# A change to a kernel

A Trainium2 kernel in raw Bass. Each change is traced through the code before it is run; then its result is given, and at the end why.

## The inputs

The reference program's inputs, by name, type and shape:

~~~text
x: float32 [8, 256, 128]
ctx_1024: float32 [8, 512, 128]
mask_BxS2_ff1: float32 [8, 512]
mask_BxS2_bf1: bool [8, 512]
L0_xattn_Wq: float32 [128, 128]
L0_xattn_bq: float32 [128]
L0_xattn_Wk: float32 [128, 128]
L0_xattn_bk: float32 [128]
L0_xattn_Wv: float32 [128, 128]
L0_xattn_bv: float32 [128]
L0_xattn_Wo: float32 [128, 128]
L0_xattn_bo: float32 [128]
L0_xattn_g0: float32 [128]
L0_xattn_b0: float32 [128]
L0_xattn_g1: float32 [128]
L0_xattn_b1: float32 [128]
L0_ffn_wqkv: float32 [2, 128, 1536]
L0_ffn_q_scale: float32 [2, 64]
L0_ffn_k_scale: float32 [2, 64]
L0_ffn_wo: float32 [2, 512, 128]
L0_ffn_ln_g: float32 [2, 128]
L0_ffn_ln_b: float32 [2, 128]
L0_ffn_w1: float32 [2, 128, 682]
L0_ffn_b1: float32 [2, 682]
L0_ffn_w2: float32 [2, 341, 128]
L0_ffn_b2: float32 [2, 128]
L1_xattn_Wq: float32 [128, 128]
L1_xattn_bq: float32 [128]
L1_xattn_Wk: float32 [128, 128]
L1_xattn_bk: float32 [128]
L1_xattn_Wv: float32 [128, 128]
L1_xattn_bv: float32 [128]
L1_xattn_Wo: float32 [128, 128]
L1_xattn_bo: float32 [128]
L1_ffn_sg: float32 [352, 128]
L1_ffn_su: float32 [352, 128]
L1_ffn_sd: float32 [128, 352]
L1_ffn_rg: float32 [7, 352, 128]
L1_ffn_ru: float32 [7, 352, 128]
L1_ffn_rd: float32 [7, 128, 352]
L1_ffn_wr: float32 [7, 128]
L1_ffn_rb: float32 [7]
L2_xattn_router_w: float32 [1, 128]
L2_xattn_q_w: float32 [128, 128]
L2_xattn_kv_w: float32 [256, 128]
L2_xattn_out_w: float32 [128, 128]
L2_ffn_Wr: float32 [128, 8]
L2_ffn_Wg: float32 [8, 128, 256]
L2_ffn_Wu: float32 [8, 128, 256]
L2_ffn_Wd: float32 [8, 256, 128]
L2_ffn_Sg: float32 [128, 256]
L2_ffn_Su: float32 [128, 256]
L2_ffn_Sd: float32 [256, 128]
L3_xattn_Wq: float32 [128, 1024]
L3_xattn_bq: float32 [1024]
L3_xattn_Wk: float32 [128, 1024]
L3_xattn_bk: float32 [1024]
L3_xattn_Wv: float32 [128, 1024]
L3_xattn_bv: float32 [1024]
L3_xattn_Wo: float32 [1024, 128]
L3_xattn_bo: float32 [128]
L3_ffn_ln1_w: float32 [128]
L3_ffn_ln1_b: float32 [128]
L3_ffn_ln2_w: float32 [128]
L3_ffn_ln2_b: float32 [128]
L3_ffn_conv_w: float32 [128, 1, 3]
L3_ffn_attn_w: float32 [128, 384]
L3_ffn_proj_w: float32 [128, 128]
L3_ffn_router_w: float32 [128, 4]
L3_ffn_expert_wv: float32 [4, 128, 1024]
L3_ffn_expert_proj: float32 [4, 512, 128]
~~~

## The kernel

This version passes the check below. Parts that the changes do not touch are left out, as marked.

~~~python
from contextlib import ExitStack
import concourse.bass as bass
from concourse import mybir
ds = bass.ds
F32 = mybir.dt.float32
BF16 = mybir.dt.bfloat16
I32 = mybir.dt.int32
U8 = mybir.dt.uint8
ALU = mybir.AluOpType
ACT = mybir.ActivationFunctionType
AX_X = mybir.AxisListType.X
AX_XY = mybir.AxisListType.XY
P = 128
B = 8
S = 256
SK = 512
C = 128
TOK = B * S
TILES = TOK // P
QT = S // P
KT = SK // P
GROUP = 512
GROUPS = TOK // GROUP
GT = GROUP // P
L0_HEADS, L0F_HEADS, L1_HEADS, L2_HEADS, L3_HEADS, L3F_HEADS = 8, 8, 16, 16, 16, 16
WIDE = 64
L0F_HID = 341
L1F_EXPERTS, L1F_HID = 7, 352
L2F_EXPERTS, L2F_HID = 8, 256
L3F_EXPERTS, L3F_HID = 4, 512
# ... lines 31 to 36 stand in the diff
CHUNKS_L0F = L0F_HEADS * WIDE // P
def pieces(n):
    return [(a, min(P, n - a)) for a in range(0, n, P)]
XW = {
    "L0x": [("wq", C), ("wq_plain", C), ("wk", C), ("wv", C), ("wo", C), ("bq", 1), ("bk", 1), ("bq_row", C), ("bv_row", C),
            ("bo_row", C), ("g0_row", C), ("b0_row", C), ("g1_row", C), ("b1_row", C), ("g0", 1), ("b0", 1)],
    "L1x": [("wq", C), ("wk", C), ("wv", C), ("wo", C), ("bq", 1), ("bk", 1), ("bv_row", C), ("bo_row", C)],
    "L2x": [("wq", C), ("wk", C), ("wv", C), ("wo", C), ("router_wide", P), ("l2_ropeq", QT * C),
            ("l2_ropek", SK), ("own_head", L2_HEADS // 2), ("lane", 1), ("earlier", QT * S)],
    "L3x": [("wq", CHUNKS_L3 * C), ("wk", CHUNKS_L3 * C), ("wv", CHUNKS_L3 * C), ("wo", CHUNKS_L3 * C),
            ("bq", CHUNKS_L3), ("bk", CHUNKS_L3), ("bv", CHUNKS_L3), ("bo_row", C)],
}
FW = {
    "L0f": [(n + str(d), c) for d in (0, 1) for n, c in (
        ("wqkv", 3 * CHUNKS_L0F * C), ("wo", CHUNKS_L0F * C), ("w1", 2 * L0F_HID), ("w2", 3 * C), ("qs_row", WIDE),
        ("ks_row", WIDE), ("g", 1), ("b", 1), ("b1", 6), ("b2_row", C))]
           + [("band", QT * S), ("xq_cos", QT * WIDE), ("xq_sin", QT * WIDE),
              ("xk_cos", QT * WIDE), ("xk_sin", QT * WIDE)],
    "L1f": [("experts", L1F_EXPERTS * (2 * L1F_HID + 3 * C)), ("gate", L1F_HID), ("up", L1F_HID), ("down", 3 * C),
            ("router", L1F_EXPERTS), ("rb_row", L1F_EXPERTS)],
    "L2f": [("experts", L2F_EXPERTS * (2 * L2F_HID + 2 * C)), ("gate", L2F_HID), ("up", L2F_HID), ("down", 2 * C),
            ("router", L2F_EXPERTS)],
    "L3f": [("experts", L3F_EXPERTS * (2 * L3F_HID + 4 * C)), ("wq", C), ("wqr", C), ("wk", C),
            ("wkr", C), ("wv", C), ("wo", C), ("conv", 3), ("g1", 1), ("b1", 1), ("g2", 1), ("b2", 1), ("g2_row", C),
            ("b2_row", C), ("router", L3F_EXPERTS), ("causal", QT * S), ("l3f_cos", 2 * S), ("l3f_sin", 2 * S)],
}
CW = [("ident", P), ("before", 64), ("above", P), ("full", TILES), ("order", 48), ("home", 2 * TILES)]
def most_tiles(experts, keep):
    return (keep * TOK + experts * (P - 1)) // P
def width(table):
    return sum(n for _, n in table)
def views(tile, table):
    out, at = {}, 0
    for name, n in table:
        out[name] = tile[:, at:at + n]
        at += n
    return out
def row(ap, *counts):
    for _ in counts:
        ap = ap.unsqueeze(1)
    return ap.broadcast_to([P, *counts, ap.shape[-1]])
def each(ap, n):
    return ap.unsqueeze(len(ap.shape)).broadcast_to([*ap.shape, n])
class Steps:
    def __init__(self, eng, sem, base=0):
        self.eng, self.sem, self.base, self.n = eng, sem, base, 0
    def done(self, ins):
        ins.then_inc(self.sem, 1)
        self.n += 1
        self.eng.wait_ge(self.sem, self.base + self.n)
class Memory:
    def __init__(self, nc, ctx):
        def sb(name, shape, dt=F32):
            return ctx.enter_context(nc.sbuf_tensor(name, shape, dt))
        self.x = sb("x", [P, TILES, C])
        self.xn = sb("xn", [P, TILES, C])
        self.h = sb("h", [P, TILES, C])
        self.o = sb("o", [P, TILES, C])
        self.hT = sb("hT", [P, TOK])
        self.ctxT = sb("ctxT", [P, B * SK])
# ... lines 97 to 127 left out
    def hold_wide(self, nc, ctx, tag):
        def sb(name, shape, dt=F32):
            return ctx.enter_context(nc.sbuf_tensor(f"{tag}_{name}", shape, dt))
# ... lines 131 to 141 left out
        self.total = sb("total", [P, 16, 2])
        self.inverse = sb("inverse", [P, 16, 2])
        self.o_now = sb("o_now", [P, C])
        q = self.qT[:, :, :].rearrange("p c n -> p (c n)")
        self.qk = q[:, 0:SK + S]
        self.qk_rest = q[:, SK + S:2 * (SK + S)]
        self.qk_part = sb("qk_part", [P, 3, SK + S], BF16)
        self.v_narrow = sb("v_narrow", [P, 2, KT, C])
        self.kS = self.kT[:, :, :].rearrange("p c n -> p (c n)").bitcast(BF16).rearrange(
            "p (two c n) -> p two c n", two=2, n=SK)
        self.qS = self.v[:, :, :].rearrange("p c n -> p (c n)").bitcast(BF16).rearrange(
            "p (two h n) -> p two h n", two=2, n=S)
        self.allowed = self.ctx_now[:, 0:QT * S // 2].bitcast(BF16).rearrange("p (t k) -> p t k", t=QT)
        self.pS = ps("pS", [P, 2, 1024])
        self.pT = ps("pT", [P, 2, 512])
        self.pO = ps("pO", [P, 2, 2, P])
        self.pG = ps("pG", [P, 512])
        self.banks = self.pS[:, :, :].rearrange("p a (b n) -> p (a b) n", b=2)
    def hold_routed(self, nc, ctx, tag, experts, keep):
        def sb(name, shape, dt=F32):
            return ctx.enter_context(nc.sbuf_tensor(f"{tag}_{name}", shape, dt))
        def ps(name, shape):
            return ctx.enter_context(nc.psum_tensor(f"{tag}_{name}", shape, F32))
        self.staged = sb("staged", [P, keep, TILES, ROW])
        self.arrived = sb("arrived", [P, RING, ROW])
        self.tokT = sb("tokens_turned", [P, 2, P])
        self.fired = sb("fired", [P, 2, 512])
        self.hid = sb("hidden", [P, 2, 512])
        self.hidT = sb("hidden_turned", [P, 2, 512])
        self.leaving = sb("leaving", [P, RING, C])
        self.back = sb("back", [P, keep, TILES, C])
        self.gated = sb("gated", [P, 2, 512])
        self.shared = sb("shared", [P, 2, 512])
        self.chosen = sb("chosen", [P, keep, TILES, experts])
        self.part = sb("part", [P, keep, TILES, experts])
        self.share = sb("share", [P, keep, TILES])
        self.slot = sb("slot", [P, keep, TILES], I32)
        self.member = sb("member", [P, TILES + 1, experts], BF16)
        self.filled = sb("filled", [P, experts, TILES])
        self.tiles_of = sb("tiles_of", [P, experts])
        self.first_parts = sb("first_parts", [P, experts, experts])
        self.first = sb("first", [P, experts])
        self.last = sb("last", [1, experts])
        self.passed = sb("passed", [1, most_tiles(experts, keep), experts])
        self.owner = sb("owner", [1, most_tiles(experts, keep)])
        self.table = sb("table", [1, most_tiles(experts, keep)], I32)
        self.pS = ps("pS", [P, 2, 1024])
        self.pT = ps("pT", [P, 2, 512])
        self.pO = ps("pO", [P, 512])
        self.pG = ps("pG", [P, 512])
        self.banks = self.pS[:, :, :].rearrange("p a (b n) -> p (a b) n", b=2)
    def hold_local(self, nc, ctx, tag):
        def sb(name, shape, dt=F32):
            return ctx.enter_context(nc.sbuf_tensor(f"{tag}_{name}", shape, dt))
        def ps(name, shape):
            return ctx.enter_context(nc.psum_tensor(f"{tag}_{name}", shape, F32))
        self.qT = sb("qT", [P, 2, CHUNKS_L0F, S])
        self.kT = sb("kT", [P, 2, CHUNKS_L0F, S])
        self.v = sb("v", [P, 3, QT, L0F_HEADS * WIDE])
        self.prob = sb("prob", [P, 3, 2, 3 * P])
        self.probT = sb("probT", [P, 2, 2, 3 * P])
        self.oT = sb("o_turned", [P, 2, CHUNKS_L0F, S])
# ... lines 204 to 209 stand in the diff
        self.inverse = sb("inverse", [P, 3, 2, QT])
        self.pS = ps("pS", [P, 2, 512])
        self.pT = ps("pT", [P, 2, 512])
        self.pO = ps("pO", [P, 512])
        self.pG = ps("pG", [P, 3, 512])
    def hold_chosen(self, nc, ctx, tag):
        def sb(name, shape, dt=F32):
            return ctx.enter_context(nc.sbuf_tensor(f"{tag}_{name}", shape, dt))
        def ps(name, shape):
            return ctx.enter_context(nc.psum_tensor(f"{tag}_{name}", shape, F32))
        pairs = L2_HEADS // 2
        self.kT = sb("kT", [P, 2, SK])
        self.q_block = sb("q_block", [P, 2, pairs // 2, 2 * L2_CAP])
        self.v = sb("v", [P, 2, KT, C])
        self.prob = sb("prob", [P, 2, 2, SK])
        self.probT = sb("probT", [P, 2, 2, SK])
        self.top = sb("row_top", [P, 2, 2])
        self.total = sb("row_total", [P, 2, pairs])
        self.inverse = sb("inverse", [P, pairs])
        self.o_pair = sb("o_pair", [P, 2, C])
        self.pS = ps("pS", [P, 4, SK])
        self.pT = ps("pT", [P, 2, 512])
        self.pO = ps("pO", [P, 512])
        self.pG = ps("pG", [P, 512])
    def hold_pairs(self, nc, ctx, tag):
        def sb(name, shape, dt=F32):
            return ctx.enter_context(nc.sbuf_tensor(f"{tag}_{name}", shape, dt))
        def ps(name, shape):
            return ctx.enter_context(nc.psum_tensor(f"{tag}_{name}", shape, F32))
        self.kT = sb("kT", [P, 3, SK])
        self.qT = sb("qT", [P, 3, S])
        self.v = sb("v", [P, 5, KT, P])
        self.prob = sb("prob", [P, 2, 2, QT, SK])
        self.probT = sb("probT", [P, 2, 2, KT, S])
        self.oT = sb("o_turned", [P, 2, CHUNKS_L3, S])
        self.mask_now = sb("mask_now", [P, 2, SK])
        self.top = sb("row_top", [P, 2, 2, QT])
        self.total = sb("row_total", [P, 2, 2, QT])
        self.inverse = sb("inverse", [P, 2, 2, QT])
        self.pS = ps("pS", [P, 4, SK])
        self.pT = ps("pT", [P, 2, 512])
        self.pO = ps("pO", [P, 512])
        self.pG = ps("pG", [P, 512])
    def hold_causal(self, nc, ctx, tag):
        def sb(name, shape, dt=F32):
            return ctx.enter_context(nc.sbuf_tensor(f"{tag}_{name}", shape, dt))
        def ps(name, shape):
            return ctx.enter_context(nc.psum_tensor(f"{tag}_{name}", shape, F32))
        quads = L3F_HEADS // 4
        self.kqS = sb("stacks", [P, 3, L3F_HEADS // 2, 2, S], BF16)
        self.prob = sb("prob_by_key", [P, 3, 3, 4 * P])
        self.v = sb("value_ones", [P, 2, QT, L3F_HEADS, C // L3F_HEADS + 1])
        self.top = sb("row_top", [P, 3, 8])
        self.top_part = sb("top_part", [P, 3, 16], BF16)
        self.top_earlier = sb("top_earlier", [P, 4])
        self.top_row = sb("top_row", [8, 3, S], BF16)
        self.inverse = sb("inverse", [P, QT, L3F_HEADS])
        self.qk = sb("qk_flat", [P, 2 * S])
        self.qk_rest = sb("qk_rest", [P, 2 * S])
        self.qk_part = sb("qk_part", [P, 2, 6, S], BF16)
# ... lines 270 to 277 left out
        def sb(name, shape, dt=F32):
            return ctx.enter_context(nc.sbuf_tensor(f"{tag}_{name}", shape, dt))
# ... lines 280 to 303 left out
    def sem(self, name):
        s = self.nc.alloc_semaphore(f"{self.name}_{name}")
        self.sems.append(s)
        return s
# ... lines 308 to 317 left out
class Normalization:
    def __init__(self, ph, tag=""):
        self.measured = ph.sem(tag + "measured")
        self.varied = ph.sem(tag + "varied")
        self.rooted = ph.sem(tag + "rooted")
        self.inverted = ph.sem(tag + "inverted")
# ... lines 324 to 326 left out
    def act(self, act, m, n, src, dst):
        act.wait_ge(self.varied, n)
        act.activation(m.std[:, :], m.var[:, :], ACT.Sqrt).then_inc(self.rooted, 1)
# ... lines 330 to 347 left out
    def rescale(self, dve, m, n, src, dst, eps):
        dve.tensor_scalar(m.var[:, :], m.moments[:, :, 1], eps, None, ALU.add).then_inc(self.varied, 1)
        dve.wait_ge(self.rooted, n)
        dve.reciprocal(m.rstd[:, :], m.std[:, :]).then_inc(self.inverted, 1)
        dve.wait_ge(self.inverted, n)
# ... lines 353 to 407 left out
def prepare(nc, m, name, mask=None):
    with Phase(nc, name + "_prepare") as ph:
        norm = Normalization(ph)
# ... lines 411 to 421 left out
        def _(dve):
            norm.dve(dve, m, 1, m.x, m.xn, 1e-5)
            if mask is not None:
                dve.wait_ge(loaded, 16)
                split_mask(Steps(dve, steps), dve, m)
# ... lines 427 to 430 left out
        def _(act):
            norm.act(act, m, 1, m.x, m.xn)
# ... lines 433 to 436 left out
        def _(pe):
            for g in (0, 2, 1, 3):
                pe.wait_ge(norm.low if g < 2 else norm.high, g % 2 + 1)
# ... lines 440 to 584 left out
def cross_phase(nc, m, name, w, heads, lag, lead, values_at, warm=0, with_q=False, mask=False, fetch=None):
    dh = C // heads
    scale = 1.0 / float(C if with_q else dh) ** 0.5
    with Phase(nc, name) as ph:
# ... lines 589 to 733 left out
        def _(dve):
            dve.memset(m.kS[:, 0, :, :], 1.0).then_inc(a.constant, 1)
            for j in a.slots:
# ... lines 737 to 771 left out
                if back is not None:
                    b, t = back
                    dve.wait_ge(a.o_turned, QT * b + t + 1)
                    dve.reciprocal(m.inverse[:, t, :], sums()[:, :, dh]).then_inc(a.o_inverted, 1)
# ... lines 776 to 807 left out
def l0_xattn_finish(nc, m, w):
    with Phase(nc, "L0x_finish") as ph:
        turned, copied, projected, biased = (ph.sem(n) for n in ("turned", "copied", "projected", "biased"))
        low_scaled, high_scaled, summed, scaled, kept = (ph.sem(n) for n in (
            "low_scaled", "high_scaled", "summed", "scaled", "kept"))
# ... lines 813 to 817 left out
        def _(dve):
# ... lines 819 to 824 left out
            for i, g in enumerate(order):
# ... lines 826 to 834 left out
                dve.scalar_tensor_tensor(out=wide(out), in0=wide(out), scalar=0.0, in1=wide(here),
                                         op0=ALU.max, op1=ALU.add).then_inc(summed, 1)
                dve.wait_ge(summed, i + 1)
# ... lines 838 to 892 left out
def xattn_finish(nc, m, name, w, x, bias=True):
    with Phase(nc, name + "_finish") as ph:
        steps, turned, copied, projected = (ph.sem(n) for n in ("steps", "turned", "copied", "projected"))
        @ph.block.vector
        def _(dve):
            st = Steps(dve, steps)
# ... lines 899 to 920 left out
def key_mask_phase(nc, m, name, mask):
    n = B * SK // P
    with Phase(nc, name + "_mask") as ph:
# ... lines 924 to 945 left out
        def _(dve):
            st = Steps(dve, steps)
# ... lines 948 to 950 left out
            st.done(dve.reciprocal(m.mask_rest[:, 0, :], m.mask_in[:, :]))
# ... lines 952 to 955 left out
def moe_phase(nc, m, name, x, experts, sizes, func, biases, row_bias=None, residual=None):
# ... lines 957 to 959 left out
    with Phase(nc, name) as ph:
# ... lines 961 to 1004 left out
        def _(dve):
            st = Steps(dve, biased)
# ... lines 1007 to 1032 left out
class Dispatch:
# ... lines 1034 to 1066 left out
    def rank_dve(self, dve, m, st):
# ... lines 1068 to 1073 left out
        if self.softmax:
# ... lines 1075 to 1078 left out
            st.done(dve.reciprocal(m.rstd[:, :], m.var[:, :]))
            st.done(dve.tensor_tensor(p, p, each(m.rstd[:, :], E), ALU.mult))
        other = p.unsqueeze(2).broadcast_to([P, TILES, E, E])
        before = m.k["before"].rearrange("p (e f) -> p e f", f=8)[:, 0:E, 0:E].unsqueeze(1).broadcast_to([P, TILES, E, E])
# ... lines 1083 to 1088 left out
        for k in range(self.keep):
            last = dve.tensor_scalar(m.chosen[:, k], rank, float(k), None, ALU.is_equal)
        st.done(last)
    def share_dve(self, dve, m, st):
# ... lines 1093 to 1098 left out
        st.done(dve.reciprocal(m.rstd[:, :], m.sum[:, :]))
        st.done(dve.tensor_tensor(m.staged[:, :, :, SHARE], m.share[:, :, :],
                                  m.rstd[:, :].unsqueeze(1).broadcast_to([P, self.keep, TILES]), ALU.mult))
    def place_dve(self, dve, m, st):
# ... lines 1103 to 1106 left out
        before = m.k["before"].rearrange("p (e f) -> p e f", f=8)[:, 0:E, 0:E]
# ... lines 1108 to 1110 left out
        st.done(dve.scalar_tensor_tensor(out=place, in0=row(m.first[:, :], TILES), scalar=float(P),
# ... lines 1112 to 1118 left out
    def list_dve(self, dve, m, st, tiles):
# ... lines 1120 to 1124 left out
        dve.tensor_scalar(m.table[:, :], m.owner[:, :], E - 1.0, float(self.stride), ALU.min,
# ... lines 1126 to 1133 left out
def routed_phase(nc, m, name, mail, w, src, hidden, bias=None, softmax=True, eps=None, shared=False, residual=None, fetch=None):
# ... lines 1135 to 1149 left out
    with Phase(nc, name) as ph:
# ... lines 1151 to 1178 left out
        def _(pool):
            pool.tensor_copy(m.staged[:, :, :, ID].bitcast(I32),
# ... lines 1181 to 1189 left out
            for j in range(J):
                pool.wait_ge(answered, j + 1)
                pool.indirect_dma_start(
                    out=mail.answer[:, :],
                    out_offset=bass.IndirectOffsetOnAxis(ap=m.arrived[:, j % RING, ID:SHARE].bitcast(I32), axis=0),
# ... lines 1195 to 1290 left out
        def _(dve):
# ... lines 1292 to 1320 left out
            st = Steps(dve, route.steps)
# ... lines 1322 to 1356 left out
def affine_phase(nc, m, name, src, dst, scale, shift, back=False, columns=None):
    with Phase(nc, name) as ph:
        steps, turned, copied = ph.sem("steps"), ph.sem("turned"), ph.sem("copied")
        norm = Normalization(ph)
# ... lines 1361 to 1363 left out
        def _(dve):
            st = Steps(dve, steps)
# ... lines 1366 to 1368 left out
            norm.dve(dve, m, 1, src, dst, 1e-5)
            if scale is not None:
                norm.scale_dve(dve, m, 1, st, dst[:, :, :], scale, shift)
# ... lines 1372 to 1379 left out
        def _(act):
            if back:
                turn_out_act(act, m, flat, turned, copied)
            norm.act(act, m, 1, src, dst)
            for g in (0, 2):
                act.wait_ge(turned, first + g + 1)
                if columns is None:
                    act.activation(m.hT[:, g * 512:(g + 1) * 512], m.banks[:, g, :], ACT.Copy)
                else:
                    act.activation(m.hT[:, g * 512:(g + 1) * 512], m.banks[:, g, :], ACT.Identity,
                                   scale=columns[0], bias=columns[1])
        @ph.block.tensor
        def _(pe):
            if back:
                turn_pe(pe, m, m.hT[:, :].rearrange("p (t c) -> p t c", c=P), turned)
            if scale is None:
                norm.wait(pe, 1)
            else:
                pe.wait_ge(steps, 2)
            turn_pe(pe, m, dst, turned)
def shift_phase(nc, m, name, y, w=None, turn_cos=None, turn_sin=None):
    half = C // 2
    with Phase(nc, name) as ph:
        turned, cleared = ph.sem("turned"), ph.sem("cleared")
        shifted = m.hT[half:C, :].rearrange("p (b s) -> p b s", s=S)
        @ph.block.gpsimd
        def _(pool):
            pool.memset(shifted[:, :, 0:1], 0.0).then_inc(cleared, 1)
            pool.wait_ge(cleared, 1)
            if w is not None:
                for n, (scale, cos, sin) in enumerate(((w["qs_row"], "xq_cos", "xq_sin"),
                                                       (w["ks_row"], "xk_cos", "xk_sin"))):
                    c = w[cos].rearrange("p (t d) -> p t d", d=WIDE)
                    s = w[sin].rearrange("p (t d) -> p t d", d=WIDE)
                    at = slice(2 * n, 2 * n + 2)
                    h = WIDE // 2
                    pool.tensor_tensor(turn_cos[:, at, :], c, row(scale, QT), ALU.mult)
                    pool.tensor_tensor(turn_sin[:, at, 0:h], s[:, :, 0:h], row(scale[:, h:WIDE], QT), ALU.mult)
                    pool.tensor_tensor(turn_sin[:, at, h:WIDE], s[:, :, h:WIDE], row(scale[:, 0:h], QT), ALU.mult)
        @ph.block.tensor
        def _(pe):
            turn_pe(pe, m, y, turned)
        def move(g, copy):
            bank = m.banks[:, g, :].rearrange("p (b s) -> p b s", s=S)
            copy(m.hT[0:half, g * 512:(g + 1) * 512], m.banks[0:half, g, :])
            copy(shifted[:, 2 * g:2 * g + 2, 1:S], bank[half:C, :, 0:S - 1])
        @ph.block.scalar
        def _(act):
            for g in (0, 2):
                act.wait_ge(turned, g + 1)
                move(g, lambda dst, src: act.activation(dst, src, ACT.Copy))
        @ph.block.vector
        def _(dve):
            for g in (1, 3):
                dve.wait_ge(turned, g + 1)
                move(g, lambda dst, src: dve.tensor_copy(dst, src))
class Bands:
    START = 2
    def __init__(self, ph):
        self.count = B * CHUNKS_L0F
        self.slots = range(-13, self.count + 8)
# ... lines 1441 to 1447 stand in the diff
        self.taken_q, self.taken_k = ph.sem("taken_q"), ph.sem("taken_k")
        self.made_v, self.taken_v = ph.sem("made_v"), ph.sem("taken_v")
        self.scored, self.topped, self.exped = ph.sem("scored"), ph.sem("topped"), ph.sem("exped")
        self.reversed, self.normed = ph.sem("reversed"), ph.sem("normed")
        self.turned, self.first_copied, self.second_copied = (ph.sem(n) for n in ("turned", "first_copied", "second_copied"))
        self.weighed, self.weighed_out = ph.sem("weighed"), ph.sem("weighed_out")
        self.projected, self.added = ph.sem("projected"), ph.sem("added")
    def is_pair(self, u):
        return 0 <= u < self.count
    def where(self, u):
        return divmod(u, CHUNKS_L0F)
    def tile_at(self, slot, firsts):
        for t, first in enumerate(firsts):
            b, late = divmod(slot - first, CHUNKS_L0F)
            if late == 0 and 0 <= b < B:
                return b, t
        return None
def local_phase(nc, m, name, w, y, turn_cos, turn_sin, fetch=None):
    CH, W = CHUNKS_L0F, CHUNKS_L0F * P
    h = WIDE // 2
    MAKE, ROTATE, MEASURE, JOIN = (-13, -12), (-12, -11), (-10, -9), (-10, -9)
    INVERT, DIVIDE, TURN, VALUE, OUT = (-8,), (-7, -6), (-3, -2), (-3, -2), (8, 11)
    with Phase(nc, name) as ph:
        a = Bands(ph)
        fetch_sync(ph, fetch)
        nth = lambda b, t: QT * b + t + 1
        bankq, bankk, bankv = (m.pG[:, n, :] for n in range(3))
        rotating = [wide(r).rearrange("p (t a n) -> p t a n", t=QT, n=W) for r in (m.h, m.o, m.sel)]
        swapped = m.key_mask[:, :].bitcast(F32).rearrange("p (t a n) -> p t a n", t=QT, n=W)
        first, second = slice(0, P), slice(P + WIDE, 3 * P)
        prob = lambda u: m.prob[:, u % 3, :, :]
        probT = lambda u, i: m.probT[:, u % 2, i, :]
        band = (w["band"][:, 0:P], w["band"][:, S + WIDE:2 * S])
        def by_head(ap):
            return ap.rearrange("p a (h d) -> p a h d", d=WIDE)
        @ph.block.gpsimd
        def _(pool):
            pool.memset(m.prob[:, :, :, P:P + WIDE].rearrange("p u i n -> p (u i) n"), 0.0).then_inc(a.blanked, 1)
            for j in a.slots:
                at = a.tile_at(j, ROTATE)
                if at is not None and at[0] >= a.START:
                    b, t = at
                    pool.wait_ge(a.taken_raw, nth(b, t))
                    pool.wait_ge(a.summed, nth(b - 1, t))
                    raw = m.raw[:, t].rearrange("p a n -> p (a n)")
                    pool.tensor_tensor(m.squares[:, t, :], raw, raw, ALU.mult).then_inc(a.squared, 1)
                at = a.tile_at(j, JOIN)
                if at is not None:
                    b, t = at
                    pool.wait_ge(a.rotated, nth(b, t))
                    here = rotating[b % 3][:, t]
                    pool.tensor_tensor(here, here, swapped[:, t], ALU.add).then_inc(a.joined, 1)
                u = j - 1
                if a.is_pair(u):
                    pool.wait_ge(a.reversed, u + 1)
                    pool.tensor_tensor(prob(u)[:, :, first], prob(u)[:, :, first],
                                       each(m.inverse[:, u % 3, :, 0], P), ALU.mult)
                    pool.tensor_tensor(prob(u)[:, :, second], prob(u)[:, :, second],
                                       each(m.inverse[:, u % 3, :, 1], P + WIDE), ALU.mult).then_inc(a.normed, 1)
                at = a.tile_at(j, DIVIDE)
                if at is not None:
                    b, t = at
                    pool.wait_ge(a.inverted, b + 1)
                    pool.wait_ge(a.joined, nth(b, t))
                    heads = rotating[b % 3][:, t].rearrange("p a (h d) -> p (a h) d", d=WIDE)
                    pool.tensor_tensor(heads, heads, each(m.inv_norm[:, t, :], WIDE), ALU.mult).then_inc(a.divided, 1)
        @ph.block.tensor
        def _(pe):
# ... lines 1516 to 1536 left out
            for j in a.slots:
                if a.is_pair(j):
                    b, c = a.where(j)
                    if c == 0:
                        pe.wait_ge(a.taken_q, nth(b, 1))
                        pe.wait_ge(a.taken_k, nth(b, 1))
# ... lines 1543 to 1545 left out
                at = a.tile_at(j, MAKE)
                if at is not None:
# ... lines 1548 to 1554 left out
                    free_qk = ((a.taken_raw, nth(b, t)),)
                at = a.tile_at(j, TURN)
                if at is not None:
# ... lines 1558 to 1560 left out
                    pe.wait_ge(a.divided, nth(b, t))
# ... lines 1562 to 1566 left out
                    free_qk = ((a.taken_q, nth(b, t)), (a.taken_k, nth(b, t)))
# ... lines 1568 to 1578 left out
                at = a.tile_at(j, VALUE)
                if at is not None:
# ... lines 1581 to 1585 left out
                    free_v = (a.taken_v, nth(b, t))
                at = a.tile_at(j, OUT)
                if at is not None:
                    b, t = at
                    pe.wait_ge(*free_v)
                    pe.wait_ge(a.weighed_out, CH * (b + 1))
                    for c in range(CH):
                        last = pe.matmul(bankv[:, 0:C], m.oT[:, b % 2, c, t * P:(t + 1) * P],
                                         w["wo"][:, c * C:(c + 1) * C], start=c == 0, stop=c == CH - 1)
                    last.then_inc(a.projected, 1)
                    free_v = (a.added, nth(b, t))
                u = j - 3
                if a.is_pair(u):
                    b, c = a.where(u)
                    pe.wait_ge(a.first_copied, u + 1)
                    pe.wait_ge(a.second_copied, u + 1)
                    pe.wait_ge(a.taken_v, nth(b, 1))
                    if u > 0:
                        pe.wait_ge(a.weighed_out, u)
                    weigh(u)
        @ph.block.scalar
        def _(act):
            for j in a.slots:
                u = j - 3
                if a.is_pair(u):
                    act.wait_ge(a.turned, u + 1)
                    if u >= 2:
                        act.wait_ge(a.weighed, u - 1)
                    act.activation(probT(u, 0), m.pT[:, 0, 0:3 * P], ACT.Copy).then_inc(a.first_copied, 1)
                u = j - 4
                if a.is_pair(u):
                    b, c = a.where(u)
                    act.wait_ge(a.weighed, u + 1)
                    if b >= 2:
                        act.wait_ge(a.projected, QT * (b - 1))
                    act.activation(m.oT[:, b % 2, c, :], m.pO[:, 0:S], ACT.Copy).then_inc(a.weighed_out, 1)
                if a.is_pair(j):
                    for t, part in enumerate((first, second)):
                        for i in range(2):
                            act.wait_ge(a.topped, 4 * j + 2 * t + i + 1)
                            act.activation(prob(j)[:, i, part], prob(j)[:, i, part], ACT.Exp, scale=-1.0,
                                           bias=m.top[:, j % 3, i, t:t + 1],
                                           accum_out=m.total[:, j % 3, i, t:t + 1]).then_inc(a.exped, 1)
                at = a.tile_at(j, MAKE)
                if at is not None:
                    b, t = at
                    act.wait_ge(a.made_qk, nth(b, t))
                    if b > a.START:
                        act.wait_ge(a.squared, nth(b - 1 - a.START, t))
                    if b > 0:
                        act.wait_ge(a.rotated, nth(b - 1, t))
                    if 0 < b < a.START:
                        act.wait_ge(a.summed, nth(b - 1, t))
                    for n, bank in enumerate((bankq, bankk)):
                        last = act.activation(m.raw[:, t, n, :], bank, ACT.Copy)
                        if b < a.START:
                            last = act.activation(m.squares[:, t, n * W:(n + 1) * W], bank, ACT.Square)
                    last.then_inc(a.taken_raw, 1)
                at = a.tile_at(j, TURN)
                if at is not None:
                    b, t = at
                    act.wait_ge(a.turned_qk, nth(b, t))
                    if b >= 2:
# ... lines 1649 to 1661 stand in the diff
                    act.wait_ge(a.made_v, nth(b, t))
                    if b >= 3:
                        act.wait_ge(a.weighed, CH * (b - 2))
                    act.activation(m.v[:, b % 3, t, :], bankv, ACT.Copy).then_inc(a.taken_v, 1)
        @ph.block.vector
        def _(dve):
            for j in a.slots:
                u = j - 1
                if a.is_pair(u):
                    dve.wait_ge(a.exped, 4 * (u + 1))
                    dve.reciprocal(m.inverse[:, u % 3, :, :], m.total[:, u % 3, :, :]).then_inc(a.reversed, 1)
                u = j - 3
                if a.is_pair(u):
                    dve.wait_ge(a.turned, u + 1)
                    if u >= 2:
                        dve.wait_ge(a.weighed, u - 1)
                    dve.tensor_copy(probT(u, 1), m.pT[:, 1, 0:3 * P]).then_inc(a.second_copied, 1)
                if a.is_pair(j):
                    dve.wait_ge(a.scored, j + 1)
                    if j == 0:
                        dve.wait_ge(a.blanked, 1)
                    if j >= 3:
                        dve.wait_ge(a.turned, j - 2)
                    for t, part in enumerate((first, second)):
                        for i in range(2):
                            place = slice(0, P) if t == 0 else slice(P, 2 * P + WIDE)
                            dve.tensor_tensor_reduce(prob(j)[:, i, part], m.pS[:, i, place], band[t], -1.0, 3.0e38,
                                                     ALU.add, ALU.min,
                                                     accum_out=m.top[:, j % 3, i, t:t + 1]).then_inc(a.topped, 1)
                turn = a.tile_at(j, ROTATE)
                if turn is not None:
                    b, t = turn
                    dve.wait_ge(a.taken_raw, nth(b, t))
                    if b >= 3:
                        dve.wait_ge(a.turned_qk, nth(b - 3, t))
                    qk, out, sw = by_head(m.raw[:, t]), by_head(rotating[b % 3][:, t]), by_head(swapped[:, t])
                    at = slice(t, 4, 2)
                    cos = turn_cos[:, at, :].unsqueeze(2).broadcast_to([P, 2, L0F_HEADS, WIDE])
                    sin = turn_sin[:, at, :].unsqueeze(2).broadcast_to([P, 2, L0F_HEADS, WIDE])
                    dve.tensor_tensor(out, qk, cos, ALU.mult)
                if turn is not None:
                    if b > 0:
                        dve.wait_ge(a.joined, nth(b - 1, t))
                    dve.tensor_tensor(sw[:, :, :, 0:h], qk[:, :, :, h:WIDE], sin[:, :, :, 0:h], ALU.mult)
                    dve.tensor_tensor(sw[:, :, :, h:WIDE], qk[:, :, :, 0:h], sin[:, :, :, h:WIDE],
                                      ALU.mult).then_inc(a.rotated, 1)
                at = a.tile_at(j, MEASURE)
                if at is not None:
                    b, t = at
                    if b < a.START:
                        dve.wait_ge(a.taken_raw, nth(b, t))
                    else:
                        dve.wait_ge(a.squared, nth(b - a.START, t))
                    if b > 0:
                        dve.wait_ge(a.inverted, b)
                    dve.tensor_reduce(m.norm[:, t, :], m.squares[:, t, :].rearrange("p (n d) -> p n d", d=WIDE), AX_X,
                                      ALU.add).then_inc(a.summed, 1)
# ... lines 1719 to 1728 stand in the diff
                    dve.wait_ge(a.turned_qk, nth(b, t))
                    if b >= 2:
                        dve.wait_ge(a.scored, CH * (b - 1))
                    dve.tensor_copy(m.qT[:, b % 2, :, t * P:(t + 1) * P],
                                    bankq.rearrange("p (c n) -> p c n", n=P)).then_inc(a.taken_q, 1)
                at = a.tile_at(j, OUT)
                if at is not None:
                    b, t = at
                    dve.wait_ge(a.projected, nth(b, t))
                    here = y[:, b * QT + t, :]
                    dve.tensor_tensor(here, here, bankv[:, 0:C], ALU.add).then_inc(a.added, 1)
def l0_ffn(nc, m, w, fetch, blanks):
    free = max(width(XW["L0x"]), width(XW["L1x"]))
    turn = m.xw[:, free:free + 8 * WIDE].rearrange("p (s n d) -> p s n d", s=2, d=WIDE)
    with ExitStack() as held:
        m.hold_wide(nc, held, "V0")
        prepare(nc, m, "L0f")
    for d in range(2):
        wd = {n[:-1]: v for n, v in w.items() if n.endswith(str(d))}
        wd.update({n: w[n] for n in ("band", "xq_cos", "xq_sin", "xk_cos", "xk_sin")})
        with ExitStack() as held:
            m.hold_wide(nc, held, f"V{2 * d + 1}")
            shift_phase(nc, m, f"L0f{d}_shift", m.xn, wd, turn[:, 0], turn[:, 1])
        with ExitStack() as held:
            m.hold_local(nc, held, f"L0f{d}")
            local_phase(nc, m, f"L0f{d}_attend", wd, m.xn, turn[:, 0], turn[:, 1], fetch if d == 0 else blanks)
        with ExitStack() as held:
            m.hold_wide(nc, held, f"V{2 * d + 2}")
            shift_phase(nc, m, f"L0f{d}_shift2", m.xn)
            affine_phase(nc, m, f"L0f{d}_norm", m.o, m.o, None, None, back=True, columns=(wd["g"], wd["b"]))
            cut = pieces(L0F_HID)
            value = lambda i: wd["w1"][:, cut[i][0]:sum(cut[i])]
            gate = lambda i: wd["w1"][:, L0F_HID + cut[i][0]:L0F_HID + sum(cut[i])]
            down = lambda i: wd["w2"][0:cut[i][1], i * C:(i + 1) * C]
            moe_phase(nc, m, f"L0f{d}_glu", m.x if d else m.xn, [(gate, value, down)], [n for _, n in cut], ACT.Gelu,
                      biases=(wd["b1"][:, 0:3], wd["b1"][:, 3:6]), row_bias=wd["b2_row"],
                      residual=m.xn if d else None)
def select_phase(nc, m, w, sel, selT):
    with Phase(nc, "L2x_select") as ph:
        (steps, spread, spread_out, owned, tied, over_pool, over_dve, counted, picked, turned, first_out, second_out,
         queries) = (ph.sem(n) for n in ("steps", "spread", "spread_out", "owned", "tied", "over_pool", "over_dve", "counted",
                                         "picked", "turned", "first_out", "second_out", "queries"))
        scores = wide(m.o)
        flags = m.kT[:, :, :].rearrange("p c n -> p (c n)").bitcast(BF16).rearrange("p (k b t i) -> p k b t i", k=2, b=B, t=QT)
        over, tie = flags[:, 0], flags[:, 1]
        product = m.v[:, :, :].rearrange("p c n -> p (c n)")[:, 0:TOK].rearrange("p (t c) -> p t c", c=P)
        ident = m.k["ident"].unsqueeze(1).broadcast_to([P, TILES, P])
        earlier = w["earlier"].rearrange("p (t i) -> p t i", t=QT)
        counts = [m.pT[:, 0, :], m.pT[:, 1, :], m.pO[:, :, :, :].rearrange("p a b n -> p (a b n)"), m.pG[:, :]]
        POOLED = 4
        def larger(eng, b, t):
            return eng.tensor_scalar(over[:, b, t, :], scores[:, b * S:(b + 1) * S], m.route[:, QT * b + t:QT * b + t + 1], None,
                                     ALU.is_lt)
        @ph.block.tensor
        def _(pe):
            for g in range(4):
                pe.matmul(m.banks[:, g, :], w["router_wide"], m.hT[:, g * 512:(g + 1) * 512], start=True,
                          stop=True).then_inc(spread, 1)
            pe.wait_ge(spread_out, 4)
            for g in range(4):
# ... lines 1789 to 1816 left out
        def _(dve):
            st = Steps(dve, steps)
# ... lines 1819 to 1850 left out
class Chosen:
    UNITS = L2_HEADS // 4
    def __init__(self, ph):
# ... lines 1854 to 1861 left out
        self.weighed, self.inverted, self.normed = ph.sem("weighed"), ph.sem("inverted"), ph.sem("normed")
# ... lines 1863 to 1868 left out
def chosen_phase(nc, m, w, sel, selT, fetch):
    KEYS, QUERIES, VALUES, NORM, SCATTER = -4, -3, -2, 6, 7
    dh = C // L2_HEADS
    with Phase(nc, "L2x_attend") as ph:
# ... lines 1873 to 1948 left out
        def _(act):
            for j in a.slots:
# ... lines 1951 to 1956 left out
                if a.is_unit(j):
# ... lines 1958 to 1960 left out
                    if i == 0 and b >= 2:
                        act.wait_ge(a.inverted, b - 1)
                    for h in range(2):
                        act.wait_ge(a.topped, 2 * j + h + 1)
                        pair = i + h * a.UNITS
                        act.activation(m.prob[:, j % 2, h, :], m.pS[:, 2 * (j % 2) + h, :], ACT.Exp,
                                       bias=m.top[:, j % 2, h:h + 1],
                                       accum_out=m.total[:, b % 2, pair:pair + 1]).then_inc(a.exped, 1)
# ... lines 1969 to 1980 left out
        def _(dve):
            for j in a.slots:
# ... lines 1983 to 2011 left out
                if b is not None:
# ... lines 2013 to 2015 left out
                    dve.reciprocal(m.inverse[:, :], m.total[:, b % 2, :]).then_inc(a.inverted, 1)
                    dve.wait_ge(a.inverted, b + 1)
# ... lines 2018 to 2028 left out
def chosen_finish(nc, m, w):
    with Phase(nc, "L2x_finish") as ph:
# ... lines 2031 to 2040 left out
        def _(dve):
            st = Steps(dve, steps)
# ... lines 2043 to 2048 left out
class Pairs:
    AHEAD = 2
    def __init__(self, ph):
# ... lines 2052 to 2058 left out
        self.inverted, self.normed = ph.sem("inverted"), ph.sem("normed")
# ... lines 2060 to 2066 left out
def wide_cross_phase(nc, m, w, fetch):
    CH = CHUNKS_L3
    with Phase(nc, "L3x_attend") as ph:
# ... lines 2070 to 2076 left out
        def _(pool):
            for u in a.slots:
# ... lines 2079 to 2083 left out
                if a.is_pair(u):
                    for h in range(2):
                        pool.wait_ge(a.inverted, 2 * u + h + 1)
# ... lines 2087 to 2164 left out
        def _(act):
            def exponential(u, h, t):
                act.wait_ge(a.topped, 4 * u + 2 * t + h + 1)
                act.activation(prob(u, h, t), prob(u, h, t), ACT.Exp, scale=-1.0, bias=m.top[:, u % 2, h, t:t + 1],
                               accum_out=m.total[:, u % 2, h, t:t + 1]).then_inc(a.exped, 1)
# ... lines 2170 to 2206 left out
        def _(dve):
# ... lines 2208 to 2222 left out
            for u in a.slots:
# ... lines 2224 to 2235 left out
                if a.is_pair(u):
                    for h in range(2):
                        dve.wait_ge(a.exped, 4 * u + 3 + h)
                        dve.reciprocal(m.inverse[:, u % 2, h, :], m.total[:, u % 2, h, :]).then_inc(a.inverted, 1)
                if a.is_pair(u - 1):
                    take_high(u - 1, 0)
                if a.is_pair(n):
# ... lines 2243 to 2246 left out
                    dve.tensor_scalar(m.qT[:, n % 3, :], G[:, 0:S], w["bq"][:, c:c + 1], 1.0 / float(WIDE) ** 0.5,
# ... lines 2248 to 2282 left out
        at = half * (P // 2)
# ... lines 2284 to 2291 left out
        at = half * (P // 2) + a.rows
# ... lines 2293 to 2352 left out
def causal_phase(nc, m, w):
    with Phase(nc, "L3f_attend") as ph:
# ... lines 2355 to 2522 left out
        def _(dve):
# ... lines 2524 to 2526 left out
            for j in a.slots:
# ... lines 2528 to 2562 left out
                for t in range(QT):
                    b = a.batch_at(n, a.QUADS + 1 + t)
                    if b is not None:
                        dve.wait_ge(a.o_turned, QT * b + t + 1)
                        dve.reciprocal(m.inverse[:, t, :], sums[:, :, dh]).then_inc(a.o_inverted, 1)
# ... lines 2568 to 2585 left out
def l3_ffn_first(nc, m, w):
    with Phase(nc, "L3f_first") as ph:
        measured, varied, inverted, ratio, rooted = (ph.sem(n) for n in (
            "measured", "varied", "inverted_var", "ratio", "rooted"))
# ... lines 2590 to 2600 left out
        def _(dve):
# ... lines 2602 to 2611 left out
            dve.reciprocal(m.rstd[:, :], m.pair_var[:, 0, :]).then_inc(inverted, 1)
            dve.wait_ge(inverted, 1)
# ... lines 2614 to 2616 left out
            dve.wait_ge(rooted, 1)
            dve.reciprocal(rsqrt[:, :, :], std[:, :, :]).then_inc(rsqrt_made, 1)
# ... lines 2619 to 2648 left out
        def _(act):
            act.wait_ge(varied, 2)
            act.activation(std[:, :, :], m.pair_var[:, :, :], ACT.Sqrt).then_inc(rooted, 1)
# ... lines 2652 to 2681 left out
def l3_ffn_last(nc, m, w):
    with Phase(nc, "L3f_last") as ph:
        turned, copied, projected, added = (ph.sem(n) for n in ("turned", "copied", "projected", "added"))
        norm = Normalization(ph)
# ... lines 2686 to 2689 left out
        def _(pe):
# ... lines 2691 to 2698 left out
            for g in order:
                pe.wait_ge(norm.low if g < 2 else norm.high, g % 2 + 1)
# ... lines 2701 to 2704 left out
        def _(act):
# ... lines 2706 to 2708 left out
            norm.act(act, m, 1, m.xn, m.o)
# ... lines 2710 to 2713 left out
        def _(dve):
# ... lines 2715 to 2721 left out
            last.then_inc(norm.measured, 1)
            norm.settle(dve, m, 1, m.xn, m.o, 1e-5)
            for n, (ready, a) in enumerate(((norm.low, 0), (norm.high, half))):
# ... lines 2725 to 2830 left out
        return np.concatenate(full, axis=1)
# ... lines 2832 to 2926 left out
~~~

## The check

Each version is built for the chip and then run in the instruction-level simulator with its race detector on. The run must end, and the outputs must be finite and agree with the reference within bounds. A version can fail by a data race, a semaphore race, a deadlock, NaN or inf, wrong values, a read of memory that it has not written, or a refusal by the build. The simulator fills memory that was never written with NaN and refuses most reads of bytes that still belong to an earlier tile.

## Change 1, to the kernel above

~~~diff
--- before.py
+++ after.py
@@ -31,6 +31,8 @@
 ROW = C + 2
 ID, SHARE = C, C + 1
 RING = 8
+ROOT_GUESS, ROOT_ROUNDS = float(0x5f3759df), 3
+ROOT_STEPS = 3 * ROOT_ROUNDS + 2
 WARM = 4
 L2_CAP = 64
 CHUNKS_L3 = L3_HEADS * WIDE // P
@@ -204,6 +206,8 @@
         self.raw = sb("raw", [P, QT, 2, L0F_HEADS * WIDE])
         self.squares = sb("squares", [P, QT, 2 * L0F_HEADS * WIDE])
         self.norm = sb("norm", [P, QT, 2 * L0F_HEADS])
+        self.guess = sb("guess", [P, QT, 2 * L0F_HEADS])
+        self.square = sb("square", [P, QT, 2 * L0F_HEADS])
         self.inv_norm = sb("inv_norm", [P, QT, 2 * L0F_HEADS])
         self.top = sb("row_top", [P, 3, 2, QT])
         self.total = sb("row_total", [P, 3, 2, QT])
@@ -1441,7 +1445,7 @@
         self.blanked = ph.sem("blanked")
         self.made_qk, self.taken_raw = ph.sem("made_qk"), ph.sem("taken_raw")
         self.squared, self.rotated = ph.sem("squared"), ph.sem("rotated")
-        self.summed, self.rooted = ph.sem("summed"), ph.sem("rooted")
+        self.summed = ph.sem("summed")
         self.bounded, self.inverted = ph.sem("bounded"), ph.sem("inverted")
         self.joined, self.divided = ph.sem("joined"), ph.sem("divided")
         self.turned_qk = ph.sem("turned_qk")
@@ -1649,13 +1653,6 @@
                         act.wait_ge(a.scored, CH * (b - 1))
                     act.activation(m.kT[:, b % 2, :, t * P:(t + 1) * P], bankk.rearrange("p (c n) -> p c n", n=P),
                                    ACT.Copy).then_inc(a.taken_k, 1)
-                at = a.tile_at(j, MEASURE)
-                if at is not None and at[1] == 1:
-                    b = at[0]
-                    act.wait_ge(a.summed, nth(b, 1))
-                    if b > 0:
-                        act.wait_ge(a.divided, nth(b - 1, 1))
-                    act.activation(m.inv_norm[:, :, :], m.norm[:, :, :], ACT.Sqrt).then_inc(a.rooted, 1)
                 at = a.tile_at(j, VALUE)
                 if at is not None:
                     b, t = at
@@ -1719,10 +1716,21 @@
                 at = a.tile_at(j, INVERT)
                 if at is not None:
                     b = at[0]
-                    dve.wait_ge(a.rooted, b + 1)
-                    dve.tensor_scalar(m.norm[:, :, :], m.inv_norm[:, :, :], 1e-12, None, ALU.max).then_inc(a.bounded, 1)
-                    dve.wait_ge(a.bounded, b + 1)
-                    dve.reciprocal(m.inv_norm[:, :, :], m.norm[:, :, :]).then_inc(a.inverted, 1)
+                    root = Steps(dve, a.bounded, b * ROOT_STEPS)
+                    total, guess, square = m.norm[:, :, :], m.guess[:, :, :], m.square[:, :, :]
+                    root.done(dve.tensor_scalar(total, total, 1e-24, None, ALU.max))
+                    root.done(dve.tensor_scalar(guess.bitcast(I32), total.bitcast(I32), -0.5, ROOT_GUESS, ALU.mult, ALU.add))
+                    root.done(dve.tensor_scalar(total, total, -0.5, None, ALU.mult))
+                    for n in range(ROOT_ROUNDS):
+                        root.done(dve.tensor_tensor(square, guess, guess, ALU.mult))
+                        root.done(dve.tensor_tensor(square, square, total, ALU.mult))
+                        if n < ROOT_ROUNDS - 1:
+                            root.done(dve.scalar_tensor_tensor(out=guess, in0=square, scalar=1.5, in1=guess, op0=ALU.add,
+                                                               op1=ALU.mult))
+                    if b > 0:
+                        dve.wait_ge(a.divided, nth(b - 1, 1))
+                    dve.scalar_tensor_tensor(out=m.inv_norm[:, :, :], in0=square, scalar=1.5, in1=guess, op0=ALU.add,
+                                             op1=ALU.mult).then_inc(a.inverted, 1)
                 at = a.tile_at(j, TURN)
                 if at is not None:
                     b, t = at
~~~

### Trace

1. The hunks in order.
 - Constants: `ROOT_GUESS`, `ROOT_ROUNDS = 3`, `ROOT_STEPS = 11`.
 - `hold_local`: adds `guess` and `square`, each [P, 2, 16] F32, 128 bytes per partition.
 - `Bands`: the semaphore `rooted` is removed; `bounded` and `inverted` stay.
 - Scalar queue: the MEASURE block is removed, with its waits on `summed` and `divided` and its Sqrt into `m.inv_norm`.
 - Vector queue, INVERT: wait on `rooted`, clamp and reciprocal give way to an inverse-root iteration over `m.norm`, `m.guess`, `m.square`, ending in `m.inv_norm`, with `bounded` as the step counter and a wait on `divided`.

2. Does the step count match the base? `root = Steps(dve, a.bounded, b * ROOT_STEPS)`. Three `done` calls come before the loop. Rounds 0 and 1 make three each, and round 2 makes two. That is 3 + 3 + 3 + 2 = 11. Batch 0 waits for 1 to 11, batch 1 for 12 to 22, batch 7 for 78 to 88. Only these instructions in the printed lines increment `bounded`, so each wait names one increment; the constant agrees.

3. Space and names. Growth is 256 bytes per partition, so no total is needed. `m.guess` is first written by the second step and read in round 0. `m.square` is written by `tensor_tensor(square, guess, guess)` before any read. `rooted` has no printed user other than the removed ones. No unwritten bytes are read under the new names.

4. Operands and arithmetic. All tensors are SBUF F32 starting at partition 0, with shape [P, 2, 16]. The bitcast step reads and writes I32; the Trainium skill says the VectorE computes in FP32 and converts integers, so the constant near 1.6e9 loses only low bits, enough for a first guess. Then `total` becomes -x/2, `square` becomes -x·y²/2, and (square + 1.5)·guess is a Newton step. Three steps bring the relative error down to rounding level. At the clamp 1e-24 the guess is about 1e12 and its square about 1e24, inside fp32. The old clamp, 1e-12 on the root, is the same bound. The values are right if the inputs are.

5. Waits that left with the scalar block: `act.wait_ge(a.summed, nth(b, 1))` and `act.wait_ge(a.divided, nth(b - 1, 1))`. The second reappears on the vector queue before the last instruction, as `dve.wait_ge(a.divided, nth(b - 1, 1))`. It guards `m.inv_norm` against Pool still reading it for the previous batch. Pool divides (b-1, 1) at slot -6 + 4(b-1) = -10 + 4b, two slots before INVERT at -8 + 4b, needing `joined` and `inverted` of the previous batch, both earlier. No cycle follows from that wait.

6. The first one has not reappeared. Who now orders the read of `m.norm` after its writer? The writer is `dve.tensor_reduce(m.norm[:, t, :], ...).then_inc(a.summed, 1)` at MEASURE, slots -10 + 4b and -9 + 4b. The reader is `root.done(dve.tensor_scalar(total, total, 1e-24, None, ALU.max))` at slot -8 + 4b, over both t. Formerly the vector queue waited on `rooted`, whose Sqrt had waited for `summed` at 2b + 2; that carried the completion of both reduces back. Now both ends are on the vector queue and no wait on `summed` stands between them.

7. Could another wait supply it? Batch 0 by hand.
 - Slot -10: the reduce of t=0, `summed` becomes 1 on completion.
 - Slot -9: ROTATE gives divmod(-9+11, 4) = (0, 2) for t=1 and (0, 3) for t=0, so nothing. The reduce of t=1 follows, raising `summed` to 2.
 - Slot -8: ROTATE of (1, 0) waits `taken_raw` at 3 and `joined` at 1, then issues three `tensor_tensor`. INVERT of batch 0 follows.
 - `taken_raw` at 3 comes from the scalar queue's MAKE of (1, 0), which waited `rotated` at 1 and, since 0 < 1 < 2, `summed` at nth(0, 0) = 1. That covers t=0 only.
 - `joined` at 1 follows Pool's JOIN of (0, 0), which waited `rotated` at 1, from slot -12.
 Nothing here proves that the reduce of t=1 has completed. `summed` at 2 is awaited by the scalar queue for MAKE of (1, 1), slot -8, whose `taken_raw` of 4 the vector queue awaits only at slot -7.

8. Is the vector queue's own order enough? The Trainium skill, on VectorE, states that the DRAIN does not make a same-engine read-after-write safe and that such a pair is treated as needing a semaphore. It also notes that one intervening op removed the staleness in the measured cases, and three `tensor_tensor` stand between here. That is an observation about stale bytes, and it puts no completion wait between the accesses. The code waits on its own increments for such pairs: `Steps.done`, the old `bounded` wait, and `dve.wait_ge(a.inverted, b)` before the next reduce. A detector that follows semaphores has no edge for `m.norm[:, 1, :]`.

9. A middle trip and the last. For b=2 the reduce of t=1 is at slot -1 and INVERT at slot 0. In between the vector queue waits for `scored` 1, `blanked` and `topped`-free work, plus ROTATE of (3, 0) with `taken_raw` 7 and `turned_qk` 1. A correction: it never waits on `topped`, only increments it. None of these depends on `summed` 6. For b=7, the reduce is at slot 19 and INVERT at 20; no ROTATE remains, and `scored` 21 and `exped` 80 concern earlier batches. The gap recurs.

10. Remaining reuse. The next reduce into `m.norm`, and the next write of `guess` and `square`, follow `dve.wait_ge(a.inverted, b)`, and the last instruction of the previous batch raises `inverted`. Within a batch every step is followed by its own wait. `m.squares` is guarded by the surviving `summed` waits of scalar MAKE at b=1 and of Pool at b of 2 or more.

11. Weighing. Arithmetic, counts, space and liveness close. What stays open is the clamp at INVERT reading and rewriting `m.norm[:, 1, :]` after the reduce with no completion wait, from batch 0 on, on every schedule. The forecast is that the race detector reports this pair on the vector engine first. The doubt is whether the detector accepts queue order with other instructions between.

Verdict before the run: it fails with a data race (chance of passing: 24 in 100).

### Result

The version failed with a data race.

~~~text
RaceCondition: Single-core race (core 0)
READ(L0f0_norm) without proper synchronization with prior op WRITE(L0f0_norm) which is DVE instruction #352, but this READ is only synchronized with DVE instructions through #351.
Prior Instruction I-4841 : DVE TensorReduce wait:S[L0f0_attend_taken_raw]>=2 out=[dt.float32@L0f0_norm_set+16:[[32, 128], [1, 16]]] in=[dt.float32@L0f0_squares_set+1024:[[2048, 128], [64, 16], [1, 64]]] op=AluOpType.add axis=AxisListType.X  update:S[L0f0_attend_summed]++1
Current Instruction I-4847 : DVE TensorScalarPtr out=[dt.float32@L0f0_norm_set:[[32, 128], [1, 32]]] in=[dt.float32@L0f0_norm_set:[[32, 128], [1, 32]], 0.000000000000000000000001] op0=AluOpType.max reverse0=False op1=AluOpType.bypass reverse1=False apply_transpose=False is_tensor_scalar_addr=False is_scalar_tensor_tensor=False is_tensor_tensor_scan=False negate_second_output=False  update:S[L0f0_attend_bounded]++1
~~~

## Trying a fix

Step 6 found it: WRITE I-4841, DVE instruction #352, is batch 0's reduce of t=1 at `norm_set+16`; READ I-4847 is the 1e-24 clamp, synchronized only through #351. INVERT needs the lost `summed` wait at `nth(b, 1)`, on the vector queue before its first step, covering both tiles.

~~~diff
--- before.py
+++ after.py
@@ -1717,4 +1717,5 @@
                 if at is not None:
                     b = at[0]
+                    dve.wait_ge(a.summed, nth(b, 1))
                     root = Steps(dve, a.bounded, b * ROOT_STEPS)
                     total, guess, square = m.norm[:, :, :], m.guess[:, :, :], m.square[:, :, :]
~~~

`summed` reaches 2b + 2 only when both reduces of batch b have completed, so the clamp is ordered after all of `m.norm`. Both reduces stand earlier on the same queue, so no cycle arises, and the next batch's increments follow the wait. Space and the count of 11 stay. The remaining doubt is a fault behind the first, such as the integer guess or an ordering that the removed scalar block carried into a left-out line. Chance of passing: 90 in 100.

The patched version passed the check.

The run confirms the patch in the simulator; the patched version was not run on a chip. It cures the fault: the clamp now waits for both reduces of its batch. The rest of the change stays: the iteration on the vector queue, and the removal of `rooted` and the Sqrt. The wait adds no order beyond what the read needs. No hidden fault showed, and the printed lines show no second place to mend.

## Why change 1 failed

The deciding rule comes from the message and the Trainium skill on VectorE: queue order and the DRAIN do not make a same-engine read-after-write safe. Before the change, the vector queue's wait on `rooted` carried the completion of both reduces back to it.

Harm on a chip is unclear (not run). The skill counts such a pair as needing a semaphore, yet its measured stale read vanished with one intervening op, and three `tensor_tensor` stand here.

The trace in hindsight. Steps 6 and 7 decided it: the lost `summed` wait, and the batch 0 run showing `taken_raw` 3 covering only t=0.

Recounted: 11 steps per batch, `summed` 2b + 2, slots -9 and -8, ROTATE of (1, 0) at -8, b=7 at 19 and 20. One order in step 7 is off, without effect: it puts the `joined` wait before all three `tensor_tensor`, but the code issues the first of them before that wait. Step 9 omits `joined` 5 at slot 0, which does not reach `summed` 6 either. Step 8 lists `dve.wait_ge(a.inverted, b)` among the waits for a read after a write, but that wait orders the next reduce's write after the earlier batch's use of `m.norm`; this does not touch the finding.

The result settles step 11's doubt: intervening ops on the queue did not satisfy the detector. The patched version has no other finding, which agrees with the closes in steps 2, 4, 5 and 10. Steps 7 and 9 also took it that the tensor queue's MAKE, whose lines are left out, brings no wait on `summed` through `made_qk`; for batch 0 the message bears this out.

To carry over. When work moves from another engine onto the engine that produced its input, list the waits of the removed block and check that the producer's completion is still awaited, directly or through another wait that implies it, since queue order on VectorE does not replace it.
